# A change to a kernel

A Trainium2 kernel in raw Bass. Each change is traced through the code before it is run; then its result is given, and at the end why.

## The inputs

From the reference program:

~~~python
kernel_name = 'mk_flamingo_gated_d1_seqx_r4_f274e8'
~~~

The reference program's inputs, by name, type and shape:

~~~text
x: float32 [4, 512, 256]
ctx_1024: float32 [4, 512, 256]
g_xattn: float32 [1]
g_ffn: float32 [1]
L0_xattn_igate_kernel: float32 [768, 4]
L0_xattn_igate_bias: float32 [4]
L0_xattn_fgate_kernel: float32 [768, 4]
L0_xattn_fgate_bias: float32 [4]
L0_xattn_outnorm_scale: float32 [256]
L0_ffn_gate_w: float32 [9, 256]
L0_ffn_dyn_gate_w: float32 [8, 128, 256]
L0_ffn_dyn_up_w: float32 [8, 128, 256]
L0_ffn_dyn_down_w: float32 [8, 256, 128]
L0_ffn_sh_gate_w: float32 [1, 512, 256]
L0_ffn_sh_up_w: float32 [1, 512, 256]
L0_ffn_sh_down_w: float32 [1, 256, 512]
~~~

## The kernel

This version passes the check below. Parts that the changes do not touch are left out, as marked.

~~~python
import concourse.bass as bass
from concourse import mybir
from contextlib import ExitStack
def gated_mlstm_moe_block(nc, A, out):
    fp32, f32r, bf16, i32 = (mybir.dt.float32, mybir.dt.float32r, mybir.dt.bfloat16, mybir.dt.int32)
    ALU = mybir.AluOpType
    ACT = mybir.ActivationFunctionType
    AX = mybir.AxisListType
    P = 128
    B, SEQ, HD = 4, 512, 256
    NH, DH = 4, 64
    DA = DH + 1
    NC = SEQ // P
    NT = B * NC
    T = B * SEQ
    KH = HD // P
    E, EI = 8, 128
    SI = 512
    IC = SI // P
    CAP = 320
    EJ = 3
    EROWS = [128, 128, 64]
    NV = 5
    AHEAD = 14
    GAP = 2
    SHIFT = 4096.0
    DVE_HOT = (2, 2, 2, 3)
    HS = SEQ // 2
    GR = 3
    NG = IC * 2
    HSTATS = (9, 17, 25, 30, 33)
    HNORM = (10, 18, 26, 31, 34)
    ADDX = (11, 19, 27, 32)
# ... lines 34 to 36 left out
    ROUTE = (17, 25, 33, 38)
    CHOOSE = (18, 26, 34, 39)
    PICK = (19, 27, 35, 40)
    COUNT = (20, 28, 36, 41)
    CAPAC = (21, 29, 37, 42)
    ONEHOT = (22, 30, 38, 43)
    LISTS = (23, 31, 38, 45)
    GATEUP = (18, 26, 34, 42)
    GRATE = (1, 1, 1, 2)
    DOWN = (24, 32, 40, 47)
    DSTEP = (2, 2, 2, 1)
# ... lines 48 to 51 left out
    LAST = max(down_at[-1], act_at[-1]) + 3
    QSCALE = float(DH) ** -0.5
    NEG = -1.0e30
    ctx = ExitStack()
    with ctx:
        def sb(name, shape, dt=fp32):
            return ctx.enter_context(nc.sbuf_tensor(name, shape, dt))
        def sem(name):
            return ctx.enter_context(nc.semaphore(name))
        def bank(name):
            return ctx.enter_context(nc.psum_tensor(name, [P, 512], fp32))
        def order(h):
            return (h % 2) * 2 + h // 2
        def due(t, starts, count=1, every=1):
            return [(b, i) for b in range(B) for i in range(count) if starts[b] + i * every == t]
        def at(t, times, count):
            return [divmod(u, count) for u, when in enumerate(times) if when == t]
        def due_half(t, starts):
            return [(b, i) for b, i in due(t, starts, 2) if b < B - 1] + [(B - 1, 0)] * (starts[B - 1] == t)
        head_parts = [(b, 0, NC) for b in range(B - 1)] + [(B - 1, 0, NC // 2), (B - 1, NC // 2, NC)]
        def bc(ap, axis, n):
            ap = ap.unsqueeze(axis)
            shape = list(ap.shape)
            shape[axis] = n
            return ap.to_broadcast(shape)
# ... lines 77 to 79 left out
        qT = sb("qT", [P, KH, T])
# ... lines 81 to 116 left out
        fmin, fabs, parts, u_row, w_row, n_row, av, av_lo = (act_sh[:, i // IC, i % IC, :] for i in range(2 * IC))
        fexp, av_hi = parts, fabs.bitcast(f32r)
        sig = sb("sig", [P, GR, 2, HS])
        a_row, negm = (sig[:, r, :, :].rearrange("p w s -> p (w s)") for r in range(2))
        sig_d = sig[:, :, :, :].rearrange("p r w s -> p r (w s)")
        m_row = sb("m_row", [P, SEQ])
        dec_row = sb("dec_row", [P, NC])
# ... lines 124 to 126 left out
        u_t = sb("u_t", [P, NC, B, NH])
        w_t = sb("w_t", [P, NC, B, NH])
        n_t = sb("n_t", [P, NC, B, NH])
        dec_t = sb("dec_t", [P, B, 2, NC])
        dexp = sb("dexp", [P, 2, NH * P])
        cmat = sb("cmat", [P, 2, NH * P])
        gi_row, gf_row = dexp[:, 0, :], dexp[:, 1, :]
        cs, mld = cmat[:, 0, :], cmat[:, 1, :]
# ... lines 135 to 170 left out
        before = sb("before", [P, NC, E])
# ... lines 172 to 208 left out
        s0_ps, s1_ps, d_ps, h_ps, t_ps, g_ps, u_ps, y_ps = (
            bank(s) for s in ("s0_ps", "s1_ps", "d_ps", "h_ps", "t_ps", "g_ps", "u_ps", "y_ps"))
# ... lines 211 to 214 left out
        qt_ps = [(s0_ps, d_ps), (s1_ps, t_ps)]
        gu_ps = [g_ps, u_ps]
        def x2T_bank(b, k):
            return (s0_ps, s1_ps)[k] if b == B - 1 else t_ps
        def route_bank(b):
            return x2T_bank(b, 0)[:, 0:NC * (E + 1)].rearrange("p (c e) -> p c e", c=NC)
        near_ps = h_ps[:, 0:NH * DA].rearrange("p (h d) -> p h d", h=NH)
        csum_ps = t_ps[:, 64:64 + NC * E].rearrange("p (c e) -> p c e", c=NC)
        slots_ps = t_ps[:, 128:128 + E * EJ * NV]
        x2_dram = nc.dram_tensor("x2_rows", (T, HD), fp32, kind="Internal").ap()
        x_v = A["x"].rearrange("p (b c) h -> b p c h", c=NC)
        v_v = A["ctx"].rearrange("p (b c) (h d) -> b p (c h) d", c=NC, h=NH)
        kT_v = A["ctxT"].rearrange("(k p) (b s) -> b p k s", p=P, s=SEQ)
        x2_v = x2_dram.rearrange("(p b c) h -> b p c h", c=NC, b=B)
        out_v = out[0:T, :].rearrange("(p b c) h -> b p c h", c=NC, b=B)
# ... lines 230 to 235 left out
        pool_step, dve_step, act_step = sem("pool_step"), sem("dve_step"), sem("act_step")
# ... lines 237 to 242 left out
        gate_w_ready = sem("gate_w_ready")
        var1_ready, rstd1_ready = sem("var1_ready"), sem("rstd1_ready")
        scale1_ready, q_ready = sem("scale1_ready"), sem("q_ready")
        qT_psum, qT_act, qT_dve = sem("qT_psum"), sem("qT_act"), sem("qT_dve")
        gates_psum, gf_ready, gi_ready = sem("gates_psum"), sem("gf_ready"), sem("gi_ready")
        softplus_ready = sem("softplus_ready")
        mrow_ready, exps_ready = sem("mrow_ready"), sem("exps_ready")
        drows_ready = sem("drows_ready")
        decsel_ready = sem("decsel_ready")
        cols_psum, cols_ready = sem("cols_psum"), sem("cols_ready")
        d_psum, dexp_ready = sem("d_psum"), sem("dexp_ready")
        scores_psum = sem("scores_psum")
# ... lines 255 to 281 left out
        def _(sp):
            for b in range(B):
                sp.dma_start(xs[:, b * NC:(b + 1) * NC, :], x_v[b]).then_inc(x_in[b], 16)
                sp.dma_start(kT[:, :, b * SEQ:(b + 1) * SEQ], kT_v[b]).then_inc(k_in[b], 16)
            for b in range(B):
                sp.dma_start(v_aug[:, b * NC:(b + 1) * NC, :, 0:DH].rearrange("p c h d -> p (c h) d"),
# ... lines 288 to 307 left out
        def _(pool):
            done = [0]
            def step(ins):
                done[0] += 1
                ins.then_inc(pool_step, 1)
                pool.wait_ge(pool_step, done[0])
# ... lines 314 to 337 left out
            pool.iota(spare_row[:, :], pattern=[[0, 1]], base=T - int(SHIFT), channel_multiplier=1,
                      allow_small_or_imprecise_dtypes=True)
            pool.iota(val[:, :, 0:1], pattern=[[0, NT * E], [0, 1]], base=-int(SHIFT), channel_multiplier=NT,
                      allow_small_or_imprecise_dtypes=True)
            pool.iota(val[:, :, 1:2].rearrange("p (n e) v -> p n (e v)", e=E), pattern=[[1, NT], [0, E]],
                      base=0, channel_multiplier=0,
                      allow_small_or_imprecise_dtypes=True).then_inc(consts_ready, 1)
            def rsqrt(m, src, dst, ready, count, signal):
                pool.wait_ge(ready, count)
                pool.tensor_tensor(dst[:, 0:m], src[:, 0:m], m_half[:, 0:m], ALU.pow).then_inc(signal, 1)
            def scaled_v(n):
                b, c = divmod(n, NC)
                if n >= 2:
                    pool.wait_ge(near_psum, n - 1)
                pool.tensor_tensor(uv[:, n % 2, :, :], v_aug[:, n, :, :], bc(u_t[:, c, b, :], 2, DA),
                                   ALU.mult).then_inc(uv_ready, 1)
            def times_up(b, i):
                m = NG * b + i
                pool.wait_ge(gated_ready, m + 1)
                if b >= 2 and i == 0:
                    pool.wait_ge(y_psum, NC * (b - 1))
                pool.tensor_tensor(act_sh[:, b % 2, i % IC, (i // IC) * HS:(i // IC + 1) * HS], sig[:, m % GR, 0, :],
                                   sig[:, m % GR, 1, :], ALU.mult).then_inc(act_ready, 1)
            def add_x(b, i):
                c = slice(i * NC // 2, (i + 1) * NC // 2)
                pool.wait_ge(z_ready, 2 * b + i + 1)
                if b == 0 and i == 0:
                    pool.wait_ge(tanh_ready, 1)
                z = heads[:, b % 2, c, :, 0:DH]
                xb = xs[:, b * NC:(b + 1) * NC, :].rearrange("p c (h d) -> p c h d", h=NH)[:, c, :, :]
                step(pool.tensor_tensor(z, z, bc(out_scale[:, :].rearrange("p (h d) -> p h d", h=NH), 1, NC // 2),
                                        ALU.mult))
                pool.tensor_tensor(xb, z, xb, ALU.add).then_inc(x1_ready, 1)
            def one_hots(b, c):
                pool.wait_ge(pk_ready, b + 1)
                if b >= 1:
                    pool.wait_ge(slots_psum, b)
                for m in range(c * E, (c + 1) * E):
                    last = pool.tensor_scalar(onehot[:, m, :], iota1[:, :], pk[:, m:m + 1], None, ALU.is_equal)
                last.then_inc(onehot_pool, 1)
            for b in range(B):
                c = slice(b * NC, (b + 1) * NC)
                rsqrt(NC, var_eps[:, c], rstd[:, c], var1_ready, b + 1, rstd1_ready)
            pool.wait_ge(cols_ready, 1)
            pool.wait_ge(v_in, 16 * B)
            pool.wait_ge(ones_ready, 1)
            scaled_v(0)
            for t in range(LAST):
                if t % 2 == 1 and (t + 1) // 2 < NT:
                    scaled_v((t + 1) // 2)
                for u in at(t, act_at, NG):
                    times_up(*u)
                for p, (b, c0, c1) in enumerate(head_parts):
                    if HSTATS[p] == t:
                        g = slice(c0 * NH, c1 * NH)
                        rsqrt((c1 - c0) * NH, var_eps[:, g], rstd[:, g], hvar_ready, p + 1, hrstd_ready)
                for u in due_half(t, ADDX):
                    add_x(*u)
# ... lines 396 to 400 left out
            def gather(first, last):
                for i in range(first, min(last, E * EJ)):
                    e, j = divmod(i, EJ)
                    pool.indirect_dma_start(
                        out=rows[e][0:EROWS[j], j, :], out_offset=None, in_=x2_dram[:, :],
                        in_offset=bass.IndirectOffsetOnAxis(ap=slot_g[0:EROWS[j], i:i + 1], axis=0),
                        bounds_check=T - 1, oob_is_err=False).then_inc(gathered[e], 16)
            def scatter_add(e):
                if e == 0:
                    pool.wait_ge(slots_ready, 2)
                pool.wait_ge(ys_ready, e + 1)
                if e >= 1:
                    pool.wait_ge(added, 16 * EJ * e)
                for j in range(EJ):
                    pool.indirect_dma_start(
                        out=out[:, :], out_offset=bass.IndirectOffsetOnAxis(
                            ap=slot_s[0:EROWS[j], e * EJ + j:e * EJ + j + 1], axis=0),
                        in_=rows[e][0:EROWS[j], j, :], in_offset=None,
                        bounds_check=T + P - 1, oob_is_err=True, compute_op=ALU.add).then_inc(added, 16)
# ... lines 420 to 430 left out
        def _(act):
            done = [0]
            def step(ins):
                done[0] += 1
                ins.then_inc(act_step, 1)
                act.wait_ge(act_step, done[0])
            act.dma_start(w_gates[:, :, :], A["w_gates"]).then_inc(small_in, 16)
            act.dma_start(b_rows[:, :], A["b_rows"]).then_inc(small_in, 16)
            act.dma_start(g_pair[:, :], A["g_pair"].partition_broadcast(P)).then_inc(small_in, 16)
            act.dma_start(out_scale[:, :], A["out_scale"].partition_broadcast(P)).then_inc(small_in, 16)
            act.dma_start(w_route[:, :, :], A["w_route"]).then_inc(small_in, 16)
            for i in range(B + 2):
                if i < B:
                    act.wait_ge(scale1_ready, i + 1)
                    if i >= 2:
                        act.wait_ge(qT_psum, KH * (i - 1))
                    for c in range(NC):
                        n = i * NC + c
                        last = act.activation(normed[:, i % 2, c, :], xs[:, n, :], ACT.Identity,
                                              scale=hscale[:, n:n + 1], bias=hshift[:, n:n + 1])
                    last.then_inc(q_ready, 1)
                if 1 <= i <= B:
                    b = i - 1
                    act.wait_ge(qT_psum, KH * b + 1)
                    act.copy(qT[:, 0, b * SEQ:(b + 1) * SEQ], qt_ps[b % 2][0][:, :]).then_inc(qT_act, 1)
                if i >= 2:
                    b = i - 2
                    act.wait_ge(gates_psum, b + 1)
                    act.copy(gf_row[32 * b:32 * b + 32, :], gate_ps[b][32:64, :]).then_inc(gf_ready, 1)
            act.wait_ge(gf_ready, B)
            step(act.activation(fabs[:, :], gf_row[:, :], ACT.Abs, bias=b_rows[:, 1:2]))
            step(act.activation(fexp[:, :], fabs[:, :], ACT.Exp, scale=-1.0))
            act.activation(fabs[:, :], fexp[:, :], ACT.Ln, bias=1.0).then_inc(softplus_ready, 1)
            act.wait_ge(mrow_ready, 1)
            act.activation(n_row[:, :], mld[:, :], ACT.Exp, scale=-1.0)
            act.activation(dec_row[:, 1:NC], dec_row[:, 1:NC], ACT.Exp)
            for c in range(NC):
                s = slice(c * P, (c + 1) * P)
                if c >= 1:
                    act.activation(w_row[:, s], negm[:, s], ACT.Exp, bias=m_row[:, c * P - 1:c * P])
                last = act.activation(u_row[:, s], a_row[:, s], ACT.Exp, bias=negm[:, (c + 1) * P - 1:(c + 1) * P])
            last.then_inc(exps_ready, 1)
            act.wait_ge(parts_ready, 1)
            act.wait_ge(row_masks_ready, 1)
            act.activation(dl[:, :], parts[:, :], ACT.Identity, scale=is_a[:, :], bias=is_m[:, :])
            act.activation(dr[:, :, order(0), :], parts[:, :].rearrange("p (c s) -> p c s", c=NC), ACT.Identity,
                           scale=m_head[:, 0:1], bias=a_head[:, 0:1]).then_inc(dl_ready, 1)
            act.wait_ge(cols_psum, 1)
            for dst, src, c0 in ((u_t, s0_ps, 0), (w_t, d_ps, 1), (n_t, h_ps, 0)):
                act.copy(dst[:, c0:NC, :, :],
                         src[:, :].rearrange("p (c b r) -> p c b r", c=NC, b=B)[:, c0:NC, :, 0:NH])
            act.copy(dec_t[:, :, :, :].rearrange("p b a c -> p (b a c)"), y_ps[:, 0:B * 2 * NC]).then_inc(cols_ready, 1)
            act.wait_ge(small_in, 16 * 5)
            act.activation(tanh_g[:, :], g_pair[:, :], ACT.Tanh).then_inc(tanh_ready, 1)
            def decay(n):
                act.wait_ge(d_psum, n + 1)
                if n >= 2:
                    act.wait_ge(c_ready, n - 1)
                act.activation(dexp[:, n % 2, :], d_ps[:, :], ACT.Exp).then_inc(dexp_ready, 1)
            def norm_heads(b, i):
                hb = heads[:, b % 2, :, :, :].rearrange("p c h d -> p (c h) d")
                act.wait_ge(hscale_ready, b + 1)
                for g in range(i * NC * NH // 2, (i + 1) * NC * NH // 2):
                    last = act.activation(hb[:, g, 0:DH], hb[:, g, 0:DH], ACT.Identity, scale=hscale[:, g:g + 1],
                                          bias=hshift[:, g:g + 1])
                last.then_inc(z_ready, 1)
            def norm_rows(b):
                act.wait_ge(scale2_ready, b + 1)
                if b >= 2:
                    act.wait_ge(x2_stored[b - 2], 16)
                    act.wait_ge(x2T_psum, KH * (b - 1))
                for c in range(NC):
                    last = act.activation(normed[:, b % 2, c, :], xs[:, b * NC + c, :], ACT.Identity,
                                          scale=scale2[:, c:c + 1], bias=shift2[:, c:c + 1])
                last.then_inc(x2_ready, 1)
            def copy_x2T(b, k):
                act.wait_ge(x2T_psum, KH * b + k + 1)
                act.copy(x2T[:, k, b * SEQ:(b + 1) * SEQ], x2T_bank(b, k)[:, :]).then_inc(x2T_ready, 1)
            def copy_route(b):
                act.wait_ge(route_psum, b + 1)
                if b >= 2:
                    act.wait_ge(t9_ready, b - 1)
                act.copy(logit[:, b % 2, :, :], route_bank(b)).then_inc(route_read, 1)
            def gate_sigmoid(b, i):
                m = NG * b + i
                act.wait_ge(gu_psum, m + 1)
                if m >= GR:
                    act.wait_ge(act_ready, m - GR + 1)
                act.activation(sig[:, m % GR, 0, :], gu_ps[m % 2][:, 0:HS], ACT.Tanh, scale=0.5)
                act.copy(sig[:, m % GR, 1, :], gu_ps[m % 2][:, HS:2 * HS]).then_inc(sig_ready, 1)
            for t in range(LAST):
                if t % 2 == 0 and t // 2 < NT:
                    decay(t // 2)
                for u in at(t, act_at, NG):
# ... lines 525 to 534 left out
                for b, _ in due(t, CHOOSE):
                    act.wait_ge(lsh_ready, b + 1)
                    act.activation(ex[:, :, :], lsh[:, :, :], ACT.Exp).then_inc(ex_ready, 1)
                for b, _ in due(t, CAPAC):
                    act.wait_ge(t9_ready, b + 1)
                    act.activation(e9[:, :, :], t9[:, :, :], ACT.Exp).then_inc(e9_ready, 1)
            def copy_xgT(e):
                act.wait_ge(xgT_psum, e + 1)
                if e >= 2:
                    act.wait_ge(du_psum, e - 1)
                act.copy(xgT[:, e % 2, 0, :], s0_ps[:, 0:CAP])
                act.copy(xgT[:, e % 2, 1, :], d_ps[:, 0:CAP]).then_inc(xgT_ready, 1)
            def weigh(e):
                act.wait_ge(dy_psum, e + 1)
                for j in range(EJ):
                    src = y_ps[:, j * HD:(j + 1) * HD] if j < 2 else t_ps[0:EROWS[2], 0:HD]
                    last = act.activation(rows[e][0:EROWS[j], j, :], src, ACT.Copy,
                                          scale=slot_w[0:EROWS[j], e * EJ + j:e * EJ + j + 1])
                last.then_inc(ys_ready, 1)
            for e in range(E + 1):
                if e < E:
                    copy_xgT(e)
                    act.wait_ge(dg_psum, e + 1)
                    if e >= 2:
                        act.wait_ge(dact_ready, e - 1)
                    act.activation(sig_d[:, e % 2, 0:CAP], g_ps[:, 0:CAP], ACT.Tanh, scale=0.5).then_inc(dsig_ready, 1)
                if e >= 1:
                    weigh(e - 1)
        @block.tensor
        def _(pe):
            pe.wait_ge(consts_ready, 1)
            def gates_k(b):
                pe.wait_ge(k_in[b], 16)
                for m in range(KH):
                    pe.matmul(gate_ps[b][0:64, :], w_rows[:, KH + m, :, :, :].rearrange("p q j h -> p (q j h)"),
                              kT[:, m, b * SEQ:(b + 1) * SEQ], start=(m == 0), stop=False)
            def gates_q(b):
                pe.wait_ge(qT_act, b + 1)
                pe.wait_ge(qT_dve, b + 1)
                for m in range(KH):
                    last = pe.matmul(gate_ps[b][0:64, :], w_rows[:, m, :, :, :].rearrange("p q j h -> p (q j h)"),
                                     qT[:, m, b * SEQ:(b + 1) * SEQ], start=False, stop=(m == KH - 1))
                last.then_inc(gates_psum, 1)
            for b in range(B):
                pe.wait_ge(q_ready, b + 1)
                if b >= 2:
                    pe.wait_ge(qT_act, b - 1)
                    pe.wait_ge(qT_dve, b - 1)
                for k, dst in enumerate(qt_ps[b % 2]):
                    for c in range(NC):
                        last = pe.transpose(dst[:, c * P:(c + 1) * P], normed[:, b % 2, c, k * P:(k + 1) * P],
                                            ident[:, :])
                    last.then_inc(qT_psum, 1)
                if b == 0:
                    pe.wait_ge(gate_w_ready, 1)
                gates_k(b)
                if b >= 1:
                    gates_q(b - 1)
            gates_q(B - 1)
            pe.wait_ge(exps_ready, 1)
            for row, dst, c0 in ((u_row, s0_ps, 0), (w_row, d_ps, 1), (n_row, h_ps, 0)):
                for c in range(c0, NC):
                    pe.transpose(dst[:, c * P:(c + 1) * P], row[:, c * P:(c + 1) * P], ident[:, :])
            pe.wait_ge(decsel_ready, 1)
            pe.matmul(y_ps[:, 0:B * 2 * NC], par_sel[:, :], dec_sel[:, :, :, :].rearrange("p b a c -> p (b a c)"),
                      start=True, stop=True).then_inc(cols_psum, 1)
            pe.wait_ge(drows_ready, 1)
            pe.wait_ge(dl_ready, 1)
            pe.wait_ge(cols_ready, 1)
            pe.wait_ge(v_in, 16 * B)
            pe.wait_ge(ones_ready, 1)
            def scores(n):
                b, c = divmod(n, NC)
                tok = slice(n * P, (n + 1) * P)
                r = slice(32 * b, 32 * b + 32)
                if n >= 1:
                    pe.wait_ge(dexp_ready, n)
                pe.matmul(d_ps[:, :], dl[r, c * P:(c + 1) * P], dr[r, c, :, :].rearrange("p h s -> p (h s)"),
                          start=True, stop=False)
                pe.matmul(d_ps[:, :], ident_b[:, :], causal_b[:, :, :].rearrange("p h s -> p (h s)"),
                          start=False, stop=True).then_inc(d_psum, 1)
                if n >= 1:
                    pe.wait_ge(far_ready, n)
                for h in range(NH):
                    g = slice(DH * (h % 2), DH * (h % 2) + DH)
                    i = h // 2
                    last = pe.matmul(qk_ps[h % 2][:, i * P:(i + 1) * P], kT[g, i, tok], qT[g, i, tok],
                                     start=True, stop=True)
                if c > 0:
                    pe.wait_ge(state_ready, n)
                    for i in range(2):
                        last = pe.matmul(far_ps[i], qT[:, i, tok], state[:, (n - 1) % 2, i, :], start=True, stop=True)
                last.then_inc(scores_psum, 1)
            def near(n):
                if n >= 0:
                    pe.wait_ge(c_ready, n + 1)
# ... lines 631 to 633 left out
                for h in range(NH if n >= 0 else 0):
                    last = pe.matmul(near_ps[:, h, :], cmat[:, n % 2, order(h) * P:(order(h) + 1) * P],
                                     v_aug[:, n, h, :], start=True, stop=True)
                if n + 1 < NT:
                    pe.wait_ge(uv_ready, n + 2)
                    for h in range(NH):
                        g = slice(DH * (h % 2), DH * (h % 2) + DH)
                        last = pe.matmul(kv_ps[g, h // 2, :], v_aug[:, n + 1, h, 0:DH], uv[:, (n + 1) % 2, h, :],
                                         start=True, stop=True)
                last.then_inc(near_psum, 1)
            def transpose_x2(b, k):
                pe.wait_ge(x2_ready, b + 1)
                if b == B - 1:
                    pe.wait_ge(far_ready, NT)
                elif k >= 1:
                    pe.wait_ge(x2T_ready, KH * b + k)
                elif b >= 1:
                    pe.wait_ge(slots_read, b)
                for c in range(NC):
                    last = pe.transpose(x2T_bank(b, k)[:, c * P:(c + 1) * P], normed[:, b % 2, c, k * P:(k + 1) * P],
                                        ident[:, :])
                last.then_inc(x2T_psum, 1)
            def route(b):
                pe.wait_ge(x2T_ready, KH * (b + 1))
                for c in range(NC):
                    s = slice((b * NC + c) * P, (b * NC + c + 1) * P)
                    for k in range(KH):
                        last = pe.matmul(route_bank(b)[:, c, :], x2T[:, k, s], w_route[:, k, :],
                                         start=(k == 0), stop=(k == KH - 1))
                last.then_inc(route_psum, 1)
            def count(b):
                pe.wait_ge(valid_ready, b + 1)
                pe.wait_ge(route_read, b + 1)
                if b >= 1:
                    pe.wait_ge(slots_read, b)
                pe.matmul(csum_ps, ones_b[:, :], bc(carry_b[:, :], 1, NC), start=True, stop=False)
                for k in range(1, NC):
                    pe.matmul(csum_ps[:, k:NC, :], ones_b[:, :], valid_b[:, 0:NC - k, :], start=False, stop=False)
                pe.matmul(csum_ps, tri_b[:, :], valid_b[:, :, :], start=False, stop=True).then_inc(csum_psum, 1)
            def list_slots(b):
                pe.wait_ge(onehot_ready, sum(DVE_HOT[:b + 1]))
                pe.wait_ge(onehot_pool, NC * (b + 1) - sum(DVE_HOT[:b + 1]))
                pe.wait_ge(val_ready, EJ * (b + 1))
                pe.wait_ge(csum_read, b + 1)
                for e in range(E):
                    for c in range(NC):
                        m = c * E + e
                        last = pe.matmul(slots_ps[:, e * EJ * NV:(e + 1) * EJ * NV], onehot[:, m, :],
                                         val_j[:, m, :, :].rearrange("p j v -> p (j v)"),
                                         start=(c == 0), stop=(c == NC - 1))
                last.then_inc(slots_psum, 1)
            def gate_up(b, i):
                m = NG * b + i
                s = slice(b * SEQ + (i // IC) * HS, b * SEQ + (i // IC + 1) * HS)
                w_i = slice((i % IC) * P, (i % IC + 1) * P)
                pe.wait_ge(x2T_ready, KH * (b + 1))
                if m == 0:
# ... lines 691 to 698 left out
            def down(b, c):
                pe.wait_ge(act_ready, NG * b + IC * (c // (NC // 2) + 1))
                if b * NC + c >= 1:
                    pe.wait_ge(o_ready, b * NC + c)
                for i in range(IC):
                    last = pe.matmul(y_ps[:, 0:HD], act_sh[:, b % 2, i, c * P:(c + 1) * P], wd_sh[:, i, :],
                                     start=(i == 0), stop=(i == IC - 1))
                last.then_inc(y_psum, 1)
            for t in range(LAST):
                n = t // 2
                if t % 2 == 0 and n < NT:
                    scores(n)
                if t % 2 == 1 and n <= NT:
                    near(n - 1)
                for u in at(t, gate_up_at, NG):
# ... lines 714 to 724 left out
            def spread(e):
                pe.wait_ge(gathered[e], 16 * EJ)
                if e >= 1:
                    pe.wait_ge(xgT_ready, e)
                for k, dst in ((0, s0_ps), (1, d_ps)):
                    for t in range(EJ):
                        m = EROWS[t]
                        last = pe.transpose(dst[:, t * P:t * P + m], rows[e][0:m, t, k * P:(k + 1) * P],
                                            ident[0:m, 0:m])
                last.then_inc(xgT_psum, 1)
            def expert_gate_up(e):
                pe.wait_ge(xgT_ready, e + 1)
                if e >= 1:
                    pe.wait_ge(dact_ready, e)
                for w, dst, signal in ((0, g_ps, dg_psum), (1, u_ps, du_psum)):
                    for k in range(KH):
                        last = pe.matmul(dst[:, 0:CAP], wgu_dyn[:, w, e, k, :], xgT[:, e % 2, k, :],
                                         start=(k == 0), stop=(k == KH - 1))
                    last.then_inc(signal, 1)
            def expert_down(e):
                pe.wait_ge(dact_ready, e + 1)
                if e >= 1:
                    pe.wait_ge(ys_ready, e)
                for t in range(EJ):
                    m = EROWS[t]
                    dst = y_ps[:, t * HD:(t + 1) * HD] if t < 2 else t_ps[0:m, 0:HD]
                    last = pe.matmul(dst, act_d[:, e % 2, t * P:t * P + m], wd_dyn[:, e, :], start=True, stop=True)
                last.then_inc(dy_psum, 1)
            pe.wait_ge(w_dyn_in, 32)
            pe.wait_ge(gated_ready, NG * B)
            pe.wait_ge(o_ready, NT)
            pe.wait_ge(slots_read, B)
            spread(0)
# ... lines 758 to 763 left out
        def _(dve):
            done = [0]
            def step(ins):
                done[0] += 1
                ins.then_inc(dve_step, 1)
                dve.wait_ge(dve_step, done[0])
            def count(ins):
                done[0] += 1
                ins.then_inc(dve_step, 1)
                return done[0]
            stats_done = [0]
            def variance(m, width, eps, mean=mean):
                dve.tensor_tensor(st_s[:, 0:m], st[:, 0:m, 1], st[:, 0:m, 4], ALU.add)
                dve.tensor_tensor(st_v[:, 0:m], st[:, 0:m, 2], st[:, 0:m, 5], ALU.add)
                step(dve.tensor_tensor(st_d[:, 0:m], st[:, 0:m, 1], st[:, 0:m, 4], ALU.subtract))
                dve.tensor_scalar(mean[:, 0:m], st_s[:, 0:m], 0.5, None, ALU.mult)
                dve.tensor_scalar(st_v[:, 0:m], st_v[:, 0:m], 1.0 / width, eps, ALU.mult, ALU.add)
                step(dve.scalar_tensor_tensor(out=st_d2[:, 0:m], in0=st_d[:, 0:m], scalar=0.25, in1=st_d[:, 0:m],
                                              op0=ALU.mult, op1=ALU.mult))
# ... lines 783 to 786 left out
            def gate_weights():
                dve.wait_ge(small_in, 16 * 5)
                for m in range(KH):
                    for q in range(2):
                        wq, wk, wv = (bc(w_gates[:, m + KH * i, q * NH:(q + 1) * NH], 1, 8) for i in range(3))
                        dve.tensor_copy(w_rows[:, m, q, :, :], wq)
                        last = dve.tensor_tensor(w_rows[:, KH + m, q, :, :], wk, wv, ALU.add)
                last.then_inc(gate_w_ready, 1)
            def row_masks():
                dve.wait_ge(consts_ready, 1)
                dve.tensor_reduce(head_of[:, :], row_of[:, :, :], AX.X, ALU.add)
                dve.tensor_reduce(pair_row[:, :, :].rearrange("p b a -> p (b a)"),
                                  row_of[:, :, :].rearrange("p (a r) (b j) -> p b j a r", a=2, j=8)[:, :, 0, :, :],
                                  AX.X, ALU.add)
                step(dve.tensor_reduce(rep_of[:, :], row_of[:, :, :].rearrange("p h (b j) -> p j b h", j=8), AX.XY, ALU.add))
                dve.tensor_tensor(is_a[:, :], rep_of[:, 0:1], rep_of[:, 1:2], ALU.add)
                dve.tensor_tensor(is_m[:, :], rep_of[:, 2:3], rep_of[:, 3:4], ALU.add)
                dve.tensor_tensor(is_hi[:, :], rep_of[:, 0:1], rep_of[:, 2:3], ALU.add)
                dve.tensor_tensor(is_lo[:, :], rep_of[:, 1:2], rep_of[:, 3:4], ALU.add)
                step(dve.tensor_tensor(parity[:, :], head_of[:, 0:2], head_of[:, 2:4], ALU.add))
                for a in range(2):
                    dve.tensor_copy(par_sel[:, a * DH:(a + 1) * DH], parity[:, a:a + 1].to_broadcast([P, DH]))
                dve.tensor_tensor(hi_less_lo[:, :], is_hi[:, :], is_lo[:, :], ALU.subtract)
                dve.tensor_tensor(m_head[:, :], head_of[:, :], is_m[:, :].to_broadcast([P, NH]), ALU.mult)
                dve.tensor_tensor(a_head[:, :], head_of[:, :], is_a[:, :].to_broadcast([P, NH]), ALU.mult).then_inc(
                    row_masks_ready, 1)
            for i in range(B + 2):
                if i < B:
                    dve.wait_ge(x_in[i], 16)
                    for c in range(NC):
                        last = dve.bn_stats(st[:, c, :], xs[:, i * NC + c, :])
                    step(last)
                    cols = slice(i * NC, (i + 1) * NC)
                    variance(NC, HD, 1e-5, mean[:, cols])
                    dve.tensor_tensor(var_eps[:, cols], st_v[:, 0:NC], st_d2[:, 0:NC], ALU.add).then_inc(var1_ready, 1)
                if 1 <= i <= B:
                    b = i - 1
                    cols = slice(b * NC, (b + 1) * NC)
                    dve.wait_ge(rstd1_ready, b + 1)
                    dve.tensor_copy(hscale[:, cols], rstd[:, cols])
                    dve.scalar_tensor_tensor(out=hshift[:, cols], in0=mean[:, cols], scalar=-1.0, in1=rstd[:, cols],
                                             op0=ALU.mult, op1=ALU.mult).then_inc(scale1_ready, 1)
                if i == 1:
                    gate_weights()
                    row_masks()
                if i >= 2:
                    b = i - 2
                    dve.wait_ge(qT_psum, KH * b + 2)
                    dve.tensor_copy(qT[:, 1, b * SEQ:(b + 1) * SEQ], qt_ps[b % 2][1][:, :]).then_inc(qT_dve, 1)
            for b in range(B):
                dve.wait_ge(gf_ready, b + 1)
                dve.tensor_copy(gi_row[32 * b:32 * b + 32, :], gate_ps[b][0:32, :]).then_inc(gi_ready, 1)
            dve.wait_ge(gi_ready, B)
            step(dve.tensor_scalar(fmin[:, :], gf_row[:, :], b_rows[:, 1:2], 0.0, ALU.add, ALU.min))
            dve.wait_ge(softplus_ready, 1)
            step(dve.tensor_tensor(fmin[:, :], fmin[:, :], fabs[:, :], ALU.subtract))
            step(dve.tensor_tensor_scan(cs[:, :], ones_row[:, :], fmin[:, :], 0.0, ALU.mult, ALU.add))
            step(dve.scalar_tensor_tensor(out=a_row[:, :], in0=gi_row[:, :], scalar=b_rows[:, 0:1], in1=cs[:, :],
                                          op0=ALU.add, op1=ALU.subtract))
            step(dve.tensor_tensor_scan(m_row[:, :], ones_row[:, :], a_row[:, :], -3.0e38, ALU.mult, ALU.max))
            dve.tensor_tensor(dec_row[:, 1:NC], m_row[:, P - 1:(NC - 1) * P:P], m_row[:, 2 * P - 1:NC * P:P],
                              ALU.subtract)
            dve.tensor_tensor(mld[:, :], cs[:, :], m_row[:, :], ALU.add)
            dve.tensor_scalar(negm[:, :], m_row[:, :], -1.0, None, ALU.mult).then_inc(mrow_ready, 1)
            dve.wait_ge(mrow_ready, 1)
            step(dve.tensor_scalar(av[:, :], a_row[:, :], is_a[:, :], None, ALU.mult))
            step(dve.scalar_tensor_tensor(out=av[:, :], in0=negm[:, :], scalar=is_m[:, :], in1=av[:, :],
                                          op0=ALU.mult, op1=ALU.add))
            dve.tensor_copy(av_hi[:, :], av[:, :])
            step(dve.tensor_scalar(av_lo[:, :], av[:, :], is_lo[:, :], None, ALU.mult))
            dve.scalar_tensor_tensor(out=parts[:, :], in0=av_hi[:, :].bitcast(fp32), scalar=hi_less_lo[:, :],
                                     in1=av_lo[:, :], op0=ALU.mult, op1=ALU.add).then_inc(parts_ready, 1)
            dve.wait_ge(exps_ready, 1)
            dve.tensor_tensor(dec_sel[:, :, :, 1:NC].rearrange("p b a c -> p (b a) c"),
                              bc(pair_row[:, :, :].rearrange("p b a -> p (b a)"), 2, NC - 1),
                              bc(dec_row[:, 1:NC], 1, 2 * B), ALU.mult).then_inc(decsel_ready, 1)
            dve.wait_ge(parts_ready, 1)
            for h in range(1, NH):
                last = dve.tensor_scalar(dr[:, :, order(h), :], parts[:, :].rearrange("p (c s) -> p c s", c=NC),
                                         m_head[:, h:h + 1], a_head[:, h:h + 1], ALU.mult, ALU.add)
            last.then_inc(drows_ready, 1)
            dve.wait_ge(tanh_ready, 1)
            dve.tensor_scalar(half_gf[:, :], tanh_g[:, 1:2], 0.5, None, ALU.mult)
            step(dve.tensor_scalar(out_scale[:, :], out_scale[:, :], tanh_g[:, 0:1], None, ALU.mult))
            def decay_scores(n):
                b, c = divmod(n, NC)
                dve.wait_ge(scores_psum, n + 1)
                dve.wait_ge(dexp_ready, n + 1)
                if n >= 2:
                    dve.wait_ge(near_psum, n)
                for a in range(2):
                    m = slice(a * 2 * P, (a + 1) * 2 * P)
                    last = dve.scalar_tensor_tensor(out=cmat[:, n % 2, m], in0=qk_ps[a], scalar=QSCALE,
                                                    in1=dexp[:, n % 2, m], op0=ALU.mult, op1=ALU.mult)
                last.then_inc(c_ready, 1)
                if c > 0:
                    for i in range(2):
                        last = dve.tensor_tensor(far[:, n % 2, 2 * i:2 * i + 2, :],
                                                 far_ps[i].rearrange("p (h d) -> p h d", h=2),
                                                 bc(w_t[:, c, b, 2 * i:2 * i + 2], 2, DA), ALU.mult)
                    last.then_inc(far_ready, 1)
                else:
                    dve.memset(far[:, n % 2, :, :], 0.0).then_inc(far_ready, 1)
            def new_state(n):
                b, c = divmod(n, NC)
                dve.wait_ge(near_psum, n + 1)
                if n == 0:
                    dve.wait_ge(spare_zero, 16)
                if n >= 2:
                    dve.wait_ge(scores_psum, n)
                if c == 0 or c == NC - 1:
                    for a in range(2):
                        g, d = slice(DH * a, DH * a + DH), slice(DA * a, DA * a + DA)
                        last = dve.tensor_copy(state[g, n % 2, :, d], kv_ps[g, :, :])
                    last.then_inc(state_ready, 1)
                else:
                    dve.wait_ge(state_ready, n)
                    for i in range(2):
                        for a in range(2):
                            g, d = slice(DH * a, DH * a + DH), slice(DA * a, DA * a + DA)
                            last = dve.scalar_tensor_tensor(
                                out=state[g, n % 2, i, d], in0=state[g, (n - 1) % 2, i, d],
                                scalar=dec_t[g, b, i, c:c + 1], in1=kv_ps[g, i, :], op0=ALU.mult, op1=ALU.add)
                    last.then_inc(state_ready, 1)
            def join(n):
                b, c = divmod(n, NC)
                dve.wait_ge(near_psum, n + 2)
                dve.wait_ge(far_ready, n + 1)
                if b >= 2 and c == 0:
                    dve.wait_ge(x1_ready, 2 * (b - 1))
                dve.scalar_tensor_tensor(
                    out=heads[:, b % 2, c, :, :].rearrange("p h d -> p (h d)"),
                    in0=far[:, n % 2, :, :].rearrange("p h d -> p (h d)"), scalar=QSCALE,
                    in1=h_ps[:, 0:NH * DA], op0=ALU.mult, op1=ALU.add).then_inc(heads_ready, 1)
                dve.wait_ge(heads_ready, n + 1)
                for h in range(NH):
                    last = dve.bn_stats(st_h[:, c * NH + h, :], heads[:, b % 2, c, h, 0:DH])
                stats_done[0] = count(last)
            def head_stats(p, b, c0, c1):
                g = slice(c0 * NH, c1 * NH)
                hb = heads[:, b % 2, :, :, :].rearrange("p c h d -> p (c h) d")[:, g, :]
                ch = "p (c h) -> p c h"
# ... lines 929 to 933 left out
                a_max = count(dve.tensor_tensor(den[:, g].rearrange(ch, h=NH), den[:, g].rearrange(ch, h=NH),
                                                n_t[:, c0:c1, b, :], ALU.max))
                difs = count(dve.tensor_tensor(st_d[:, g], st_h[:, g, 1], st_h[:, g, 4], ALU.subtract))
                m2 = count(dve.tensor_tensor(st_v[:, g], st_h[:, g, 2], st_h[:, g, 5], ALU.add))
# ... lines 938 to 951 left out
                dve.tensor_scalar(var_eps[:, g], st_v[:, g], 1e-6, None, ALU.add).then_inc(hvar_ready, 1)
            def head_norm(p, b, c0, c1):
                g = slice(c0 * NH, c1 * NH)
                dve.wait_ge(hrstd_ready, p + 1)
                if b >= 1:
# ... lines 957 to 964 left out
                hb = heads[:, b % 2, :, :, :].rearrange("p c h d -> p (c h) d")
                for i in range(c0 * NH, c1 * NH):
                    last = dve.tensor_scalar(hb[:, i, 0:DH], hb[:, i, 0:DH], hscale[:, i:i + 1], hshift[:, i:i + 1],
                                             ALU.mult, ALU.add)
                step(last)
                z = heads[:, b % 2, c0:c1, :, 0:DH]
                xb = xs[:, b * NC + c0:b * NC + c1, :].rearrange("p c (h d) -> p c h d", h=NH)
                step(dve.tensor_tensor(z, z, bc(out_scale[:, :].rearrange("p (h d) -> p h d", h=NH), 1, c1 - c0),
                                       ALU.mult))
                dve.tensor_tensor(xb, z, xb, ALU.add).then_inc(x1_ready, 1)
            def norm2_stats(b):
                dve.wait_ge(x1_ready, 2 * (b + 1))
                for c in range(NC):
                    last = dve.bn_stats(st[:, c, :], xs[:, b * NC + c, :])
                step(last)
                variance(NC, HD, 1e-5, mean2)
                dve.tensor_tensor(var2[:, :], st_v[:, 0:NC], st_d2[:, 0:NC], ALU.add).then_inc(var2_ready, 1)
# ... lines 982 to 1095 left out
            def weights(b):
# ... lines 1097 to 1101 left out
                dve.wait_ge(dve_step, inverse)
                scale = count(dve.tensor_scalar(rsum[:, :], rsum[:, :], half_gf[:, :], None, ALU.mult))
                kept = count(dve.tensor_tensor(rw[:, :, :], rw[:, :, :], kf, ALU.mult))
                dve.wait_ge(dve_step, scale)
                step(dve.tensor_tensor(sdyn[:, :], sdyn[:, :], rsum[:, :], ALU.mult))
                step(dve.tensor_tensor(rw[:, :, :], rw[:, :, :], bc(sdyn[:, :], 2, E), ALU.mult))
# ... lines 1108 to 1118 left out
                for j in range(EJ):
                    dve.scalar_tensor_tensor(out=val_j[:, :, j, :], in0=bc(tile_j[:, :], 2, NV), scalar=float(j),
                                             in1=vb, op0=ALU.is_equal,
                                             op1=ALU.mult).then_inc(val_ready, 1)
            def one_hots(b, c):
                m = slice(c * E, (c + 1) * E)
                dve.tensor_tensor(onehot[:, m, :], bc(iota1[:, :], 1, E), bc(pk[:, m], 2, P),
                                  ALU.is_equal).then_inc(onehot_ready, 1)
            def add_slots(b):
                dve.wait_ge(slots_psum, b + 1)
                sf = slots[:, :, :, :].rearrange("p e j v -> p (e j v)")
                dve.tensor_tensor(sf, sf, slots_ps, ALU.add).then_inc(slots_read, 1)
                dve.wait_ge(slots_read, b + 1)
            def gated(b, i):
                m = NG * b + i
                dve.wait_ge(sig_ready, m + 1)
                dve.scalar_tensor_tensor(out=sig[:, m % GR, 0, :], in0=sig[:, m % GR, 0, :], scalar=1.0,
                                         in1=gu_ps[m % 2][:, 0:HS], op0=ALU.add, op1=ALU.mult).then_inc(gated_ready, 1)
            def shared_out(b, c):
                n = b * NC + c
                dve.wait_ge(y_psum, n + 1)
                dve.scalar_tensor_tensor(out=xs[:, n, :], in0=y_ps[:, 0:HD], scalar=w_shared[:, n:n + 1],
                                         in1=xs[:, n, :], op0=ALU.mult, op1=ALU.add).then_inc(o_ready, 1)
            for t in range(LAST):
                n = t // 2
                if t % 2 == 0 and n < NT:
                    decay_scores(n)
                if t % 2 == 1 and 1 <= n <= NT:
                    join(n - 1)
                if t % 2 == 1 and n < NT:
                    new_state(n)
                for u in at(t, act_at, NG):
                    gated(*u)
                for u in at(t - 1, down_at, NC):
                    shared_out(*u)
                for p, part in enumerate(head_parts):
                    if HSTATS[p] == t:
                        head_stats(p, *part)
                for p, part in enumerate(head_parts):
                    if HNORM[p] == t:
                        head_norm(p, *part)
                for b, _ in due(t, STATS2):
                    norm2_stats(b)
                for b, _ in due(t, NORM2):
                    norm2(b)
                for b, _ in due(t, CHOOSE):
                    choose(b)
                for b, _ in due(t, PICK):
                    pick(b)
                for b, _ in due(t, CAPAC):
                    capacity(b)
                    weights(b)
                for b, _ in due(t, ONEHOT):
                    for c in range(DVE_HOT[b]):
                        one_hots(b, c)
                for b, _ in due(t, LISTS):
                    add_slots(b)
                if t == LISTS[B - 1]:
# ... lines 1177 to 1184 left out
            for e in range(E):
                dve.wait_ge(dsig_ready, e + 1)
                step(dve.scalar_tensor_tensor(out=sig_d[:, e % 2, 0:CAP], in0=sig_d[:, e % 2, 0:CAP], scalar=1.0,
                                              in1=g_ps[:, 0:CAP], op0=ALU.add, op1=ALU.mult))
                dve.wait_ge(du_psum, e + 1)
                if e >= 2:
                    dve.wait_ge(dy_psum, e - 1)
                dve.tensor_tensor(act_d[:, e % 2, :], sig_d[:, e % 2, 0:CAP], u_ps[:, 0:CAP],
                                  ALU.mult).then_inc(dact_ready, 1)
def kernel(**inputs):
# ... lines 1195 to 1198 left out
    P, KH = 128, 2
    def lay(t):
        return np.ascontiguousarray(t)
# ... lines 1202 to 1206 left out
    laid = {
# ... lines 1208 to 1216 left out
        "b_rows": lay(np.tile(np.stack([a["L0_xattn_igate_bias"], a["L0_xattn_fgate_bias"]], axis=1), (32, 1))),
# ... lines 1218 to 1222 left out
    aps = {k: nc.dram_tensor(f"in_{k}", v.shape, fp32, kind="ExternalInput").ap() for k, v in laid.items()}
    out = nc.dram_tensor("out_rows", (2048 + P, 256), fp32, kind="ExternalOutput").ap()
# ... lines 1225 to 1228 left out
~~~

## The check

Each version is built for the chip and then run in the instruction-level simulator with its race detector on. The run must end, and the outputs must be finite and agree with the reference within bounds. A version can fail by a data race, a semaphore race, a deadlock, NaN or inf, wrong values, a read of memory that it has not written, or a refusal by the build. The simulator fills memory that was never written with NaN and refuses most reads of bytes that still belong to an earlier tile.

## Change 1, to the kernel above

~~~diff
--- before.py
+++ after.py
@@ -462,21 +462,23 @@
             step(act.activation(fexp[:, :], fabs[:, :], ACT.Exp, scale=-1.0))
             act.activation(fabs[:, :], fexp[:, :], ACT.Ln, bias=1.0).then_inc(softplus_ready, 1)
             act.wait_ge(mrow_ready, 1)
-            act.activation(n_row[:, :], mld[:, :], ACT.Exp, scale=-1.0)
-            act.activation(dec_row[:, 1:NC], dec_row[:, 1:NC], ACT.Exp)
+            tile = [slice(c * P, (c + 1) * P) for c in range(NC)]
             for c in range(NC):
-                s = slice(c * P, (c + 1) * P)
-                if c >= 1:
-                    act.activation(w_row[:, s], negm[:, s], ACT.Exp, bias=m_row[:, c * P - 1:c * P])
-                last = act.activation(u_row[:, s], a_row[:, s], ACT.Exp, bias=negm[:, (c + 1) * P - 1:(c + 1) * P])
+                last = act.activation(u_row[:, tile[c]], a_row[:, tile[c]], ACT.Exp,
+                                      bias=negm[:, (c + 1) * P - 1:(c + 1) * P])
             last.then_inc(exps_ready, 1)
+            for c in range(1, NC):
+                last = act.activation(w_row[:, tile[c]], negm[:, tile[c]], ACT.Exp, bias=m_row[:, c * P - 1:c * P])
+            last.then_inc(exps_ready, 1)
+            act.activation(dec_row[:, 1:NC], dec_row[:, 1:NC], ACT.Exp).then_inc(exps_ready, 1)
+            act.activation(n_row[:, :], mld[:, :], ACT.Exp, scale=-1.0).then_inc(exps_ready, 1)
             act.wait_ge(parts_ready, 1)
             act.wait_ge(row_masks_ready, 1)
             act.activation(dl[:, :], parts[:, :], ACT.Identity, scale=is_a[:, :], bias=is_m[:, :])
             act.activation(dr[:, :, order(0), :], parts[:, :].rearrange("p (c s) -> p c s", c=NC), ACT.Identity,
                            scale=m_head[:, 0:1], bias=a_head[:, 0:1]).then_inc(dl_ready, 1)
             act.wait_ge(cols_psum, 1)
-            for dst, src, c0 in ((u_t, s0_ps, 0), (w_t, d_ps, 1), (n_t, h_ps, 0)):
+            for dst, src, c0 in ((u_t, t_ps, 0), (w_t, g_ps, 1), (n_t, u_ps, 0)):
                 act.copy(dst[:, c0:NC, :, :],
                          src[:, :].rearrange("p (c b r) -> p c b r", c=NC, b=B)[:, c0:NC, :, 0:NH])
             act.copy(dec_t[:, :, :, :].rearrange("p b a c -> p (b a c)"), y_ps[:, 0:B * 2 * NC]).then_inc(cols_ready, 1)
@@ -591,8 +593,8 @@
                 if b >= 1:
                     gates_q(b - 1)
             gates_q(B - 1)
-            pe.wait_ge(exps_ready, 1)
-            for row, dst, c0 in ((u_row, s0_ps, 0), (w_row, d_ps, 1), (n_row, h_ps, 0)):
+            for i, (row, dst, c0) in enumerate(((u_row, t_ps, 0), (w_row, g_ps, 1), (n_row, u_ps, 0))):
+                pe.wait_ge(exps_ready, (1, 2, 4)[i])
                 for c in range(c0, NC):
                     pe.transpose(dst[:, c * P:(c + 1) * P], row[:, c * P:(c + 1) * P], ident[:, :])
             pe.wait_ge(decsel_ready, 1)
@@ -600,7 +602,6 @@
                       start=True, stop=True).then_inc(cols_psum, 1)
             pe.wait_ge(drows_ready, 1)
             pe.wait_ge(dl_ready, 1)
-            pe.wait_ge(cols_ready, 1)
             pe.wait_ge(v_in, 16 * B)
             pe.wait_ge(ones_ready, 1)
             def scores(n):
@@ -819,22 +820,24 @@
                     cols = slice(i * NC, (i + 1) * NC)
                     variance(NC, HD, 1e-5, mean[:, cols])
                     dve.tensor_tensor(var_eps[:, cols], st_v[:, 0:NC], st_d2[:, 0:NC], ALU.add).then_inc(var1_ready, 1)
-                if 1 <= i <= B:
-                    b = i - 1
-                    cols = slice(b * NC, (b + 1) * NC)
-                    dve.wait_ge(rstd1_ready, b + 1)
+                if i == 2:
+                    row_masks()
+                if i >= 3:
+                    b = i - 3
+                    dve.wait_ge(qT_psum, KH * b + 2)
+                    dve.tensor_copy(qT[:, 1, b * SEQ:(b + 1) * SEQ], qt_ps[b % 2][1][:, :]).then_inc(qT_dve, 1)
+                if i < B:
+                    dve.wait_ge(rstd1_ready, i + 1)
                     dve.tensor_copy(hscale[:, cols], rstd[:, cols])
                     dve.scalar_tensor_tensor(out=hshift[:, cols], in0=mean[:, cols], scalar=-1.0, in1=rstd[:, cols],
                                              op0=ALU.mult, op1=ALU.mult).then_inc(scale1_ready, 1)
                 if i == 1:
                     gate_weights()
-                    row_masks()
-                if i >= 2:
-                    b = i - 2
-                    dve.wait_ge(qT_psum, KH * b + 2)
-                    dve.tensor_copy(qT[:, 1, b * SEQ:(b + 1) * SEQ], qt_ps[b % 2][1][:, :]).then_inc(qT_dve, 1)
+            for b in range(B - 1, B):
+                dve.wait_ge(qT_psum, KH * b + 2)
+                dve.tensor_copy(qT[:, 1, b * SEQ:(b + 1) * SEQ], qt_ps[b % 2][1][:, :]).then_inc(qT_dve, 1)
             for b in range(B):
-                dve.wait_ge(gf_ready, b + 1)
+                dve.wait_ge(gates_psum, b + 1)
                 dve.tensor_copy(gi_row[32 * b:32 * b + 32, :], gate_ps[b][0:32, :]).then_inc(gi_ready, 1)
             dve.wait_ge(gi_ready, B)
             step(dve.tensor_scalar(fmin[:, :], gf_row[:, :], b_rows[:, 1:2], 0.0, ALU.add, ALU.min))
@@ -856,7 +859,7 @@
             step(dve.tensor_scalar(av_lo[:, :], av[:, :], is_lo[:, :], None, ALU.mult))
             dve.scalar_tensor_tensor(out=parts[:, :], in0=av_hi[:, :].bitcast(fp32), scalar=hi_less_lo[:, :],
                                      in1=av_lo[:, :], op0=ALU.mult, op1=ALU.add).then_inc(parts_ready, 1)
-            dve.wait_ge(exps_ready, 1)
+            dve.wait_ge(exps_ready, 3)
             dve.tensor_tensor(dec_sel[:, :, :, 1:NC].rearrange("p b a c -> p (b a) c"),
                               bc(pair_row[:, :, :].rearrange("p b a -> p (b a)"), 2, NC - 1),
                               bc(dec_row[:, 1:NC], 1, 2 * B), ALU.mult).then_inc(decsel_ready, 1)
@@ -1143,10 +1146,10 @@
                 n = t // 2
                 if t % 2 == 0 and n < NT:
                     decay_scores(n)
+                if t % 2 == 1 and n < NT:
+                    new_state(n)
                 if t % 2 == 1 and 1 <= n <= NT:
                     join(n - 1)
-                if t % 2 == 1 and n < NT:
-                    new_state(n)
                 for u in at(t, act_at, NG):
                     gated(*u)
                 for u in at(t - 1, down_at, NC):
~~~

### Trace

**Step 1. The hunks.**
- Hunk 1 (ACT): `exps_ready` goes from one increment to four, in the order u_row, w_row, dec_row, n_row. The column copies now read `t_ps`, `g_ps`, `u_ps` in place of `s0_ps`, `d_ps`, `h_ps`.
- Hunk 2 (PE): the three sets of transposes write those banks and wait for `exps_ready` 1, 2 and 4.
- Hunk 3 (PE): `pe.wait_ge(cols_ready, 1)` before `scores` is removed.
- Hunk 4 (DVE): the hscale/hshift block moves into its own batch's trip, `row_masks` moves to i=2, and the `qT` k=1 copies move to i-3 with a tail for b=3. The gi copies wait for `gates_psum` where they waited for `gf_ready`.
- Hunk 5 (DVE): `dec_sel` waits for `exps_ready` 3.
- Hunk 6 (DVE): `new_state` is issued before `join`.

**Step 2. Do the exps_ready counts cover each reader?** All four increments are on ACT, which the Trainium skill's tensor page calls strict FIFO. Count 1 rides on u_row for c=3, count 2 on w_row for c=3, 3 on dec_row and 4 on n_row. PE waits 1 for u, 2 for w and 4 for n. Its w_row transposes start at c0=1, and the ACT loop writes w_row for c=1..3, so the unwritten tile 0 is not read. DVE reads `dec_row[:, 1:NC]` after 3. The counts match.

**Step 3. Are the new transpose banks free?** `t_ps` was last read by the DVE `qT` copy for b=3; `gates_q(3)` waits for `qT_dve` 4 earlier on PE. `gate_ps` is defined in left-out lines; whichever of these banks it uses, `exps_ready` 1 follows `mrow_ready`, which DVE increments after all four gi copies, and follows ACT's own gf copies. Gate reads therefore precede the transposes.

**Step 4. What did the removed cols_ready wait protect?** It kept `scores(0)` off `s0_ps` and `d_ps` while ACT copied columns out of them. Those copies now read `t_ps`, `g_ps`, `u_ps` and `y_ps`. `scores(0)` writes `d_ps` and `qk_ps`; the definitions of `qk_ps` and `far_ps` are left out, though `transpose_x2` waiting on `far_ready` for `s0_ps`/`s1_ps` suggests those banks. The earlier contents of `d_ps` were read before `qT_dve` 3, which PE has met.

The first kv matmul, `near(-1)`, waits for `uv_ready` 1, and Pool issues `scaled_v(0)` only after `cols_ready` 1. DVE readers of `w_t`, `n_t` and `dec_t` come after `dexp_ready` 1, whose ACT instruction follows the column copies in FIFO order. ACT's late read of `mld` (`cmat[:, 1, :]`) also precedes `dexp_ready`, on which `decay_scores` waits. Nothing printed breaks here.

**Step 5. Can the reordered DVE loop stall?** Trip 0: stats 0, `var1_ready` 1, Pool answers `rstd1_ready` 1, `scale1_ready` 1. Trip 1: `scale1_ready` 2, then `gate_weights`. Trip 2: `row_masks`, `scale1_ready` 3. Trip 3: the copy for b=0 waits `qT_psum` 2, which PE reaches from `q_ready` 1; then `qT_dve` 1 and `scale1_ready` 4.

ACT at i=2 waits `gates_psum` 1. PE gives that in its b=1 trip after `qT_act` 1 and `qT_dve` 1, both reachable. Trips 4 and 5 wait for `qT_psum` 4 and 6; the tail waits for 8, which PE reaches at b=3 from `q_ready` 4 and `qT_dve` 2. The four copies are b=0..3, so `gates_q(3)` meets `qT_dve` 4. There is no cycle. `cols` is set under `i < B` in the same trip that uses it.

**Step 6. gi copies against gf copies in PSUM.** DVE reads `gate_ps[b][0:32, :]` and ACT reads `gate_ps[b][32:64, :]`, now possibly at once. If the base partition is quadrant-aligned, these are different quadrants of one bank, which the Trainium skill's PSUM page measured as clean on the chip. That page also gives the simple rule by whole bank, but the measured case closes this question.

**Step 7. What else did the gf_ready wait order?** The SBUF operand `gf_row = dexp[:, 1, :]` is written by ACT with `act.copy(gf_row[32 * b:32 * b + 32, :], gate_ps[b][32:64, :]).then_inc(gf_ready, 1)`. DVE reads all of it in `step(dve.tensor_scalar(fmin[:, :], gf_row[:, :], b_rows[:, 1:2], 0.0, ALU.add, ALU.min))`.

Before the change, the loop ending in `gf_ready` 4 stood in front of that read. Now the lines before it are `dve.wait_ge(gates_psum, b + 1)`, the gi copy, and `dve.wait_ge(gi_ready, B)`. `gi_ready` is incremented by DVE itself, so it says nothing about ACT. `dve.wait_ge(softplus_ready, 1)`, which does follow ACT's gf work, stands after the fmin instruction.

Is there an indirect order? `gates_psum` 4 comes from `gates_q(3)`, which waits for `qT_act` 4. ACT increments that at i=4, after the gf copies of b=0 (i=2) and b=1 (i=3), so rows 0..63 are ordered. The copy for b=2 comes after the `qT` copy in the same ACT trip, so it is not covered. The copy for b=3 itself waits for `gates_psum` 4, the same event that releases DVE. Rows 64..127 of `gf_row` are therefore written by ACT and read by DVE with no order between them. DVE's gi copy usually takes about as long as ACT's gf copy, but time is not an ordering.

**Step 8. new_state before join.** For n=1, `new_state(1)` waits for `near_psum` 2, the same count that `join(0)` waits for; for n=15 both wait for 16. `scores_psum` n is already implied by `decay_scores`. The bank waits at the top of `near` are left out, but PE has no printed need for `join(n-1)` before `near_psum` n+1. No stall follows from the printed lines.

**Step 9. Weighing.** The bank moves, the `exps_ready` counts and the loop reorder close. Step 7 does not: the read of `gf_row[64:128]` lost its only wait on `gf_ready`, and this holds on every schedule as an unordered pair. Should DVE actually run ahead, it would read unwritten `dexp` bytes. The forecast is a data race on `gf_row` between ACT's copy and DVE's fmin.

Verdict before the run: it fails with a data race (chance of passing: 4 in 100).

### Result

The version failed with a data race.

~~~text
RaceCondition: Single-core race (core 0)
READ(dexp) without proper synchronization with prior op WRITE(dexp) which is Activation instruction #28, but this READ is only synchronized with Activation instructions through #27.
Prior Instruction I-560 : ACT TensorCopy wait:S[gates_psum]>=3 out=[dt.float32@dexp_set+66048:[[1024, 32], [1, 512]]] in=[dt.float32@y_ps_set+16384:[[512, 32], [1, 512]]]  update:S[gf_ready]++1
Current Instruction I-2229 : DVE TensorScalarPtr wait:S[gi_ready]>=4 out=[dt.float32@act_sh_set:[[4096, 128], [1, 512]]] in=[dt.float32@dexp_set+512:[[1024, 128], [1, 512]], dt.float32@b_rows_set+1:[[2, 128], [1, 1]], 0] op0=AluOpType.add reverse0=False op1=AluOpType.min reverse1=False apply_transpose=False is_tensor_scalar_addr=False is_scalar_tensor_tensor=False is_tensor_tensor_scan=False negate_second_output=False  update:S[dve_step]++1
~~~

## Trying a fix

Step 7 found this. I-560 is the `gf_row` copy for b=2: it waits `gates_psum`>=3, writes 32 partitions of `dexp`, and increments `gf_ready`. I-2229 is the 128-partition fmin read, waiting only for DVE's own `gi_ready`. A repair must supply all four ACT copies before that read.

~~~diff
--- before.py
+++ after.py
@@ -841,4 +841,5 @@
                 dve.tensor_copy(gi_row[32 * b:32 * b + 32, :], gate_ps[b][0:32, :]).then_inc(gi_ready, 1)
             dve.wait_ge(gi_ready, B)
+            dve.wait_ge(gf_ready, B)
             step(dve.tensor_scalar(fmin[:, :], gf_row[:, :], b_rows[:, 1:2], 0.0, ALU.add, ALU.min))
             dve.wait_ge(softplus_ready, 1)
~~~

`gf_ready` reaches B only after ACT's copy for b=3, so the fmin read follows every write of `gf_row`, while the gi copies still start on `gates_psum`. ACT's four copies need nothing that DVE does after this wait, so no deadlock arises. The remaining risk is a second fault: the left-out lines at the top of `near` may have relied on `join` standing before `new_state`. The printed bank moves and counts hold, so a pass is likely. Chance of passing: 84 in 100.

The patched version passed the check.

The run confirms that the added wait closes the race under this check; the patched version was not run on a chip. It cures the fault without excess order, since the `fmin` read needs all four copies. The gi copies still start on `gates_psum`, so nothing the change sought is given up. The forecast's risk at the top of `near` was a guess at left-out lines. The other hunks were not tested one by one.

## Why change 1 failed

A wait orders a read only after the work that its count implies. Before the change, `dve.wait_ge(gf_ready, b + 1)` in the gi loop also protected the later `fmin` read, through program order on DVE. A chip would be exposed too: the Trainium skill's architecture overview says that engines run independently and that unsynchronised access to the same memory is a real hazard. Wrong values on a chip were not observed.

The trace in hindsight. Step 7 decided it: it asked what else the `gf_ready` wait ordered, and followed `gates_psum` 4 back to `qT_act` 4. Its remark on how long the two copies take was a guess, and it rightly gave it no weight.

Step 6 made its answer depend on aligned quadrants; the message's input offset, 16384 = 32 × 512, puts ACT's read for b=2 at partition 32.

Steps 4 and 8 rested partly on left-out lines (`qk_ps`, `far_ps`, the top of `near`). The patched version passes with the one added wait, so the bank moves, the removed `cols_ready` wait and the `new_state` order stand together under this check, which does not show that they hold on a chip. No second fault showed.

To carry over. When a wait is swapped for an earlier semaphore to release one consumer sooner, list every later read or write, on that engine or on an engine that it signals, that relied on the old wait, and trace what the new count implies about the other engine's instructions one by one. A wait on the engine's own increments, such as `gi_ready` here, does not replace it.
